# A change to a kernel

A Trainium2 kernel in raw Bass. Each change is traced through the code before it is run; then its result is given, and at the end why.

## The inputs

From the reference program:

~~~python
kernel_name = 'mk_xattn_ffn_d1_seqx_r2_7a18c0'
~~~

The reference program's inputs, by name, type and shape:

~~~text
x: float32 [16, 512, 512]
ctx_1024: float32 [16, 77, 512]
mask_Bx1xSxS2_ik0: int32 [16, 1, 512, 77]
L0_xattn_w_q: float32 [512, 512]
L0_xattn_b_q: float32 [512]
L0_xattn_w_k: float32 [512, 512]
L0_xattn_b_k: float32 [512]
L0_xattn_w_v: float32 [512, 512]
L0_xattn_b_v: float32 [512]
L0_xattn_w_out: float32 [512, 512]
L0_xattn_b_out: float32 [512]
L0_ffn_ln_gamma: float32 [512]
L0_ffn_ln_beta: float32 [512]
L0_ffn_fc1_q: int32 [512, 2048]
L0_ffn_fc1_scales: float32 [4, 2048]
L0_ffn_fc1_bias: float32 [2048]
L0_ffn_fc2_q: int32 [2048, 512]
L0_ffn_fc2_scales: float32 [16, 512]
L0_ffn_fc2_bias: float32 [512]
~~~

## The kernel

This version passes the check below. Parts that the changes do not touch are left out, as marked.

~~~python
from contextlib import ExitStack
import concourse.bass as bass
from concourse import mybir
F32 = mybir.dt.float32
F32R = mybir.dt.float32r
I32 = mybir.dt.int32
ALU = mybir.AluOpType
ACT = mybir.ActivationFunctionType
AX = mybir.AxisListType
P = 128
HI, LO = 0, 1
PASSES = ((HI, HI), (HI, LO), (LO, HI))
BATCH, SEQ, DM = 16, 512, 512
KEYS = 77
HEADS, DK = 16, 32
FF = 2048
EPS = 1e-5
ZERO_POINT = 128.0
SCALE = float(DK) ** -0.5
MASKED = -1.0e30
TT = SEQ // P
KT = DM // P
HG = P // DK
GK = HG * KEYS
NF = FF // P
CUTS = (0, 103, 206, GK)
CTX = BATCH * KEYS
# ... lines 28 to 34 stand in the diff
        for j in range(HG):
            a, b = max(CUTS[t], j * KEYS), min(CUTS[t + 1], (j + 1) * KEYS)
            if a < b:
                out.append((t, a - CUTS[t], a - j * KEYS, b - a, j))
    return out
def wait(eng, sem, value):
    if isinstance(value, int) and value <= 0:
        return
    eng.wait_ge(sem, value)
def by_parity(b, par):
    return b - par if par else b
def one(ap, b):
    return ap[b:b + 1] if isinstance(b, int) else ap[bass.ds(b, 1)]
def keys_and_values(nc, outer, ctxT, wT, b_k, b_v, k_dram, v_dram, w_q, w_o, k_diag, v_diag):
# ... lines 49 to 51 left out
    with ExitStack() as ctx:
        def sb(name, shape, dt=F32):
            return ctx.enter_context(nc.sbuf_tensor(name, shape, dt))
        def sem(name):
            return ctx.enter_context(nc.semaphore(name))
        raw = [sb(f"w_raw{i}", [P, KT, DM]) for i in range(2)]
        ctx_raw = [sb(f"ctx_raw{i}", [P, KT, CHUNK]) for i in range(2)]
        w_k = sb("w_k", [P, 2, KT, DM], F32R)
        w_v = sb("w_v", [P, 2, KT, DM], F32R)
        ctx_s = sb("ctx_split", [P, 2, KT, CTX], F32R)
        bk = sb("bk_col", [P, KT])
        bv = sb("bv_row", [P, DM])
        k_out = [sb(f"k_out{i}", [P, 2, CHUNK], F32R) for i in range(2)]
        v32 = [sb(f"v32_{i}", [P, DM]) for i in range(2)]
        v_out = [sb(f"v_out{i}", [P, 2, DM], F32R) for i in range(2)]
        bank = [ctx.enter_context(nc.psum_tensor(f"kv_bank{i}", [P, 512], F32)) for i in range(4)]
        split_to = [w_k, w_v, w_q, w_o]
        factor = [1.0, 1.0, SCALE, 1.0]
        w_in = [sem(f"w_in{i}") for i in range(4)]
        c_in = [sem(f"ctx_in{i}") for i in range(NC)]
        bias_in = sem("kv_bias_in")
        w_hi, w_lo = sem("kv_w_hi"), sem("kv_w_lo")
        c_hi, c_lo = sem("ctx_hi"), sem("ctx_lo")
        full = sem("kv_full")
        k_hi, k_lo = sem("k_hi"), sem("k_lo")
        v_sum, v_hi, v_lo = sem("v_sum"), sem("v_hi"), sem("v_lo")
        k_kept = [sem(f"k_kept{i}") for i in range(2)]
        v_kept = [sem(f"v_kept{i}") for i in range(2)]
        block = ctx.enter_context(nc.Block())
        NK = NC * KT
        @block.sync
        def _(sp):
            def load_w(i):
                sp.dma_start(raw[i % 2][:, :, :], wT[i].rearrange("(k p) n -> p k n", p=P)).then_inc(w_in[i], 16)
# ... lines 86 to 92 left out
            sp.dma_start(bv[:, :], b_v.partition_broadcast(P)).then_inc(bias_in, 16)
# ... lines 94 to 122 left out
        def _(act):
            def hi_w(i):
                act.wait_ge(w_in[i], 16)
                nc.scalar.activation(split_to[i][:, HI, :, :], raw[i % 2][:, :, :], ACT.Copy,
                                     scale=factor[i]).then_inc(w_hi, 1)
            def hi_ctx(c):
                act.wait_ge(c_in[c], 16)
                nc.scalar.activation(ctx_s[:, HI, :, c * CHUNK:(c + 1) * CHUNK], ctx_raw[c % 2][:, :, :],
                                     ACT.Copy).then_inc(c_hi, 1)
# ... lines 132 to 138 left out
            for n in range(NK):
# ... lines 140 to 143 left out
                nc.scalar.activation(k_out[n % 2][:, HI, :], bank[n % 4][:, 0:CHUNK], ACT.Identity,
                                     bias=bk[:, g:g + 1]).then_inc(k_hi, 1)
                if n in (4, 8):
                    hi_w(1 + n // 4)
            for r, (row, rows) in enumerate(ROWS):
# ... lines 149 to 151 left out
                nc.scalar.activation(v_out[r % 2][0:rows, HI, :], v32[r % 2][0:rows, :], ACT.Copy).then_inc(v_hi, 1)
        @block.vector
        def _(dve):
            def lo_w(i):
                dve.wait_ge(w_hi, i + 1)
                nc.vector.scalar_tensor_tensor(
                    out=split_to[i][:, LO, :, :], in0=raw[i % 2][:, :, :], scalar=factor[i],
                    in1=split_to[i][:, HI, :, :].bitcast(F32), op0=ALU.mult, op1=ALU.subtract).then_inc(w_lo, 1)
            def lo_ctx(c):
                dve.wait_ge(c_hi, c + 1)
                cols = slice(c * CHUNK, (c + 1) * CHUNK)
                nc.vector.tensor_tensor(ctx_s[:, LO, :, cols], ctx_raw[c % 2][:, :, :],
                                        ctx_s[:, HI, :, cols].bitcast(F32), ALU.subtract).then_inc(c_lo, 1)
# ... lines 165 to 170 left out
            for n in range(NK):
                g = n % KT
                dve.wait_ge(k_hi, n + 1)
                nc.vector.scalar_tensor_tensor(
                    out=k_out[n % 2][:, LO, :], in0=bank[n % 4][:, 0:CHUNK], scalar=bk[:, g:g + 1],
                    in1=k_out[n % 2][:, HI, :].bitcast(F32), op0=ALU.add, op1=ALU.subtract).then_inc(k_lo, 1)
                if n in (4, 8):
                    lo_w(1 + n // 4)
            def lo_v(r):
                rows = ROWS[r][1]
                dve.wait_ge(v_hi, r + 1)
                nc.vector.tensor_tensor(v_out[r % 2][0:rows, LO, :], v32[r % 2][0:rows, :],
                                        v_out[r % 2][0:rows, HI, :].bitcast(F32), ALU.subtract).then_inc(v_lo, 1)
            for r, (row, rows) in enumerate(ROWS):
                dve.wait_ge(full, NK + r + 1)
                wait(dve, v_lo, r - 1)
                nc.vector.tensor_tensor(v32[r % 2][0:rows, :], bank[(NK + r) % 4][0:rows, :], bv[0:rows, :],
                                        ALU.add).then_inc(v_sum, 1)
# ... lines 189 to 192 left out
        def _(pe):
            for n in range(NK):
# ... lines 195 to 201 left out
                for i, (s, m) in enumerate(PASSES):
                    for k in range(KT):
                        mm = nc.tensor.matmul(bank[n % 4][:, 0:CHUNK], w_k[:, s, k, g * P:(g + 1) * P],
                                              ctx_s[:, m, k, c * CHUNK:(c + 1) * CHUNK],
                                              start=(i == 0 and k == 0), stop=(i == 2 and k == KT - 1))
                mm.then_inc(full, 1)
            pe.wait_ge(w_lo, 2)
            for r, (row, rows) in enumerate(ROWS):
# ... lines 210 to 213 left out
                for i, (s, m) in enumerate(PASSES):
                    for k in range(KT):
                        mm = nc.tensor.matmul(bank[(NK + r) % 4][0:rows, :], ctx_s[:, s, k, row:row + rows],
# ... lines 217 to 241 left out
def attention(nc, x, mask, b_q, b_o, ident_dram, k_dram, v_dram, x2_dram, w_q, w_o, k_diag, v_diag):
    with ExitStack() as ctx:
        def sb(name, shape, dt=F32):
            return ctx.enter_context(nc.sbuf_tensor(name, shape, dt))
        def sem(name):
            return ctx.enter_context(nc.semaphore(name))
        ident = sb("ident", [P, P])
# ... lines 249 to 270 left out
        bias = sb("bias", [P, 2, TT, KEYS])
        score = ctx.enter_context(nc.psum_tensor("score", [P, TT, 512], F32))
        work = [ctx.enter_context(nc.psum_tensor(f"work{i}", [P, 512], F32)) for i in range(2)]
        tbank = [ctx.enter_context(nc.psum_tensor(f"tbank{i}", [P, 512], F32)) for i in range(2)]
        const_in = sem("const_in")
# ... lines 276 to 279 left out
        half_set, ln_own, var_done, rstd_done, ln_done, xn_done = (
            sem(n) for n in ("half_set", "ln_own", "var_done", "rstd_done", "ln_done", "xn_done"))
# ... lines 282 to 284 left out
        x_hi, q_hi, a_hi = sem("x_hi"), sem("q_hi"), sem("a_hi")
# ... lines 286 to 288 left out
        def run(eng, start, body, end):
            start()
            body(0, 0)
            body(1, 1)
            with eng.Fori(1, BATCH // 2 - 1) as pair:
                body(pair * 2, 0)
                body(pair * 2 + 1, 1)
            body(BATCH - 2, 0)
            body(LAST, 1)
            end()
        def exists(b):
            return not isinstance(b, int) or 0 <= b < BATCH
# ... lines 301 to 365 left out
            def end():
                store_x2(LAST - 1, 3)
                for t in range(TT):
                    load_res(LAST, t)
                for t in range(TT):
                    store_x2(LAST, t)
                for t in range(TT):
                    sp.wait_ge(x2_out[t], 16 * BATCH)
# ... lines 374 to 376 left out
            def finish_ln(b):
                if exists(b):
                    pool.wait_ge(var_done, b * 2 + 2)
                    wait(pool, xn_done, b * TT)
                    nc.gpsimd.tensor_tensor(rstd[:, :], var_eps[:, :], minus_half[:, :], ALU.pow).then_inc(rstd_done, 1)
                    pool.wait_ge(rstd_done, b + 1)
                    nc.gpsimd.tensor_tensor(shift[:, :], neg_mean[:, :], rstd[:, :], ALU.mult).then_inc(ln_done, 1)
# ... lines 384 to 410 left out
            def end():
                for t in range(TT):
                    add_bo(LAST, t)
# ... lines 414 to 455 left out
            def a_his(b, par, g):
                if exists(b):
                    act.wait_ge(work_full, ordinal(f"V{g}", b) + 1)
                    if g == 0 and exists(b - 2):
                        act.wait_ge(work_full, ordinal("O3", b - 2) + 1)
                    nc.scalar.activation(aT[:, par, HI, g, :], work[bank_of(f"V{g}", b)][:, :],
                                         ACT.Copy).then_inc(a_hi, 1)
# ... lines 463 to 498 left out
            def end():
                a_his(LAST, 1, 3)
            run(act, start, body, end)
        @block.vector
        def _(dve):
            def token_stats(b, tiles):
                if exists(b):
                    if tiles[0] == 0:
                        dve.wait_ge(x_in, b * 16 + 16)
                        wait(dve, ln_done, b)
                    for t in tiles:
                        nc.vector.bn_stats(stats[:, t, :], x_sb[:, t, :]).then_inc(ln_own, 1)
# ... lines 511 to 540 left out
            def a_los(b, par, g):
                if exists(b):
                    dve.wait_ge(a_hi, b * KT + (g + 1))
                    nc.vector.tensor_tensor(aT[:, par, LO, g, :], work[bank_of(f"V{g}", b)][:, :],
                                            aT[:, par, HI, g, :].bitcast(F32), ALU.subtract).then_inc(work_free, 1)
# ... lines 546 to 602 left out
            def body(b, par):
# ... lines 604 to 637 left out
            def end():
                project(LAST - 1, 3)
                a_los(LAST, 1, 3)
                for t in range(TT):
                    project(LAST, t)
            run(dve, start, body, end)
        @block.tensor
        def _(pe):
            def free_bank(what, b):
                wait(pe, work_free, ordinal(what, b) - 1)
                return work[bank_of(what, b)]
            def free_tile_bank(what, b):
                wait(pe, t_lo, ordinal(what, b) - 1)
                return tbank[bank_of(what, b)]
            def transpose_x(b, k):
                if exists(b):
                    if k == 0:
                        pe.wait_ge(xn_done, b * TT + TT)
                    to = free_tile_bank(f"A{k}", b)
                    for t in range(TT):
                        mm = nc.tensor.transpose(to[:, t * P:(t + 1) * P], x_sb[:, t, k * P:(k + 1) * P],
                                                 ident[:, :])
                    mm.then_inc(t_full, 1)
            def queries(b, g):
                if exists(b):
                    to = free_bank(f"Q{g}", b)
                    if g == 0:
                        pe.wait_ge(t_lo, ordinal("A3", b) + 1)
                    for i, (s, m) in enumerate(PASSES):
                        for k in range(KT):
                            mm = nc.tensor.matmul(to[:, :], w_q[:, s, k, g * P:(g + 1) * P], xT[:, m, k, :],
                                                  start=(i == 0 and k == 0), stop=(i == 2 and k == KT - 1))
                    mm.then_inc(work_full, 1)
            def scores(b, par, g):
                if exists(b):
                    pe.wait_ge(work_free, ordinal(f"Q{g}", b) + 1)
                    if g == 0:
                        pe.wait_ge(k_in[par], by_parity(b, par) * (8 * HG) + 16 * HG)
                    wait(pe, masked, b * KT + g)
                    for t in range(TT):
                        for i, (s, m) in enumerate(PASSES):
                            mm = nc.tensor.matmul(score[:, t, 0:GK], qT[:, g % 2, s, t * P:(t + 1) * P],
                                                  k_diag[:, par, m * KT + g, :], start=(i == 0), stop=(i == 2))
                    mm.then_inc(score_full, 1)
            def transpose_p(b, g, t):
                if t == 0:
                    pe.wait_ge(normed, b * KT + (g + 1))
                to = free_tile_bank(f"T{g}{t}", b)
                for tt in range(TT):
                    mm = nc.tensor.transpose(to[0:CUTS[t + 1] - CUTS[t], tt * P:(tt + 1) * P],
                                             prob[:, g, tt, CUTS[t]:CUTS[t + 1]], ident[:, :])
                mm.then_inc(t_full, 1)
            def weigh_values(b, par, g):
                if exists(b):
                    to = free_bank(f"V{g}", b)
                    pe.wait_ge(t_lo, ordinal(f"T{g}2", b) + 1)
                    if g == 0:
                        pe.wait_ge(v_in[par], (by_parity(b, par) + 2) * (8 * len(value_pieces())))
                    for t in range(3):
                        n = CUTS[t + 1] - CUTS[t]
                        for i, (s, m) in enumerate(PASSES):
                            mm = nc.tensor.matmul(to[:, :], v_diag[0:n, par, t, s * KT + g, :],
                                                  pT[0:n, g % 2, m, t, :],
                                                  start=(t == 0 and i == 0), stop=(t == 2 and i == 2))
                    mm.then_inc(work_full, 1)
            def project(b, par, t):
                if exists(b):
                    to = free_bank(f"O{t}", b)
                    if t == 0:
                        pe.wait_ge(work_free, ordinal("V3", b) + 1)
                    for i, (s, m) in enumerate(PASSES):
                        for g in range(KT):
                            mm = nc.tensor.matmul(to[:, :], aT[:, par, s, g, t * P:(t + 1) * P], w_o[:, m, g, :],
                                                  start=(i == 0 and g == 0), stop=(i == 2 and g == KT - 1))
                    mm.then_inc(work_full, 1)
            def start():
                pe.wait_ge(const_in, 48)
# ... lines 715 to 725 left out
            def body(b, par):
# ... lines 727 to 746 left out
                        weigh_values(b, par, g - 1)
            def end():
                project(LAST - 1, 0, 3)
                weigh_values(LAST, 1, 3)
                for t in range(TT):
                    project(LAST, 1, t)
            run(pe, start, body, end)
def feed_forward(nc, x2_dram, out, ident_dram, gamma, beta, q1, s1, b1, q2, s2, b2):
    with ExitStack() as ctx:
        def sb(name, shape, dt=F32):
# ... lines 757 to 779 stand in the diff
        carrier = sb("carrier3", [P, 2])
        h_scale, h_shift = rstds[:, 1, :], sb("h_shift", [P, TT])
        u_scale, u_shift = sb("u_scale", [P, TT]), sb("u_shift", [P, TT])
        y = sb("y", [P, 2, SEQ])
# ... lines 784 to 809 stand in the diff
            body(1, 1)
            with eng.Fori(1, BATCH // 2 - 1) as pair:
                body(pair * 2, 0)
                body(pair * 2 + 1, 1)
            body(BATCH - 2, 0)
            body(LAST, 1)
            end()
        def exists(b):
# ... lines 818 to 829 stand in the diff
                if exists(b):
                    if exists(b - 2):
                        sp.wait_ge(out_kept[par], by_parity(b, par) * (8 * TT))
                    sp.dma_start(x2[:, par, :, :], one(x2_dram, b).rearrange("o (t p) n -> (o p) t n", p=P)
                                 ).then_inc(x2_in[par], 16)
            def store(b, par):
                if exists(b):
                    for t in range(TT):
                        sp.wait_ge(out_ready, b * TT + (t + 1))
# ... lines 839 to 868 stand in the diff
                    store(b - 1, 1 - par)
                    load_x2(b + 1, 1 - par)
            def end():
                store(LAST, 1)
                for i in range(2):
                    sp.wait_ge(out_kept[i], 8 * TT * BATCH)
            run(sp, start, body, end)
        @block.gpsimd
        def _(pool):
            def residual(b, par):
                if exists(b):
                    for t in range(TT):
                        pool.wait_ge(r_done, b * TT + (t + 1))
                        nc.gpsimd.tensor_tensor(x2[:, par, t, :], x2[:, par, t, :], b2_half[:, :],
                                                ALU.add).then_inc(res_done, 1)
            def finish_ln(b):
                if exists(b):
                    pool.wait_ge(var_done, b * 3 + 3)
                    wait(pool, r_done, b * TT)
                    nc.gpsimd.tensor_tensor(rstds[:, :, :], var_eps[:, :, :], minus_half[:, :, :],
                                            ALU.pow).then_inc(rstd_done, 1)
                    pool.wait_ge(rstd_done, b + 1)
                    nc.gpsimd.tensor_tensor(h_shift[:, :], neg_mean[:, :], h_scale, ALU.mult).then_inc(ln_done, 1)
# ... lines 892 to 1001 stand in the diff
                        nc.vector.bn_aggr(mv[:, t, :], stats[:, t, :]).then_inc(own, 1)
                    mean, var = mv[:, :, 0], mv[:, :, 1]
                    dve.wait_ge(own, b * 8 + 8)
                    nc.vector.tensor_scalar(var_eps[:, 0, :], var, EPS, None, ALU.add).then_inc(var_done, 1)
# ... lines 1006 to 1081 stand in the diff
            def transpose_h(b, k):
# ... lines 1083 to 1119 stand in the diff
                    pe.wait_ge(w2_lo, f + 1)
                for t in range(TT):
                    if f == 0 and exists(b - 1):
                        pe.wait_ge(out_ready, b * TT + (t - 3))
                    for i, (s, m) in enumerate(PASSES):
                        mm = nc.tensor.matmul(acc[:, t, :], a[:, f % 2, s, t * P:(t + 1) * P], w2[:, m, f, :],
# ... lines 1126 to 1150 stand in the diff
              out):
    k_dram = nc.dram_tensor("k_kept_dram", (BATCH, P, 2, KT, KEYS), F32R, kind="Internal").ap()
    v_dram = nc.dram_tensor("v_kept_dram", (CTX, 2 * DM), F32R, kind="Internal").ap()
    x2_dram = nc.dram_tensor("x2_kept_dram", (BATCH, SEQ, DM), F32, kind="Internal").ap()
    with ExitStack() as ctx:
        w_q = ctx.enter_context(nc.sbuf_tensor("w_q", [P, 2, KT, DM], F32R))
        w_o = ctx.enter_context(nc.sbuf_tensor("w_o", [P, 2, KT, DM], F32R))
        k_diag = ctx.enter_context(nc.sbuf_tensor("k_diag", [P, 2, 2 * KT, GK], F32R))
        v_diag = ctx.enter_context(nc.sbuf_tensor("v_diag", [P, 2, 3, 2 * KT, P], F32R))
        keys_and_values(nc, ctx, ctxT, (wkT, wvT, wqT, woT), b_k, b_v, k_dram, v_dram, w_q, w_o, k_diag, v_diag)
        attention(nc, x, mask, b_q, b_o, ident, k_dram, v_dram, x2_dram, w_q, w_o, k_diag, v_diag)
    feed_forward(nc, x2_dram, out, ident, gamma, beta, q1, s1, b1, q2, s2, b2)
def kernel(x, ctx_1024, mask_Bx1xSxS2_ik0, L0_xattn_w_q, L0_xattn_b_q, L0_xattn_w_k, L0_xattn_b_k, L0_xattn_w_v,
           L0_xattn_b_v, L0_xattn_w_out, L0_xattn_b_out, L0_ffn_ln_gamma, L0_ffn_ln_beta, L0_ffn_fc1_q,
           L0_ffn_fc1_scales, L0_ffn_fc1_bias, L0_ffn_fc2_q, L0_ffn_fc2_scales, L0_ffn_fc2_bias):
    import numpy as np
    import concourse.bacc as bacc
    from concourse.bass_utils import run_bass_kernel_spmd
    def column(v):
        return np.asarray(v).reshape(-1, P).T
    arrays = {
        "x": x,
        "ctxT": np.asarray(ctx_1024).reshape(CTX, DM).T,
        "mask": np.asarray(mask_Bx1xSxS2_ik0).reshape(BATCH, SEQ, KEYS),
        "wqT": np.asarray(L0_xattn_w_q).T,
        "b_q": column(L0_xattn_b_q),
        "wkT": np.asarray(L0_xattn_w_k).T,
        "b_k": column(L0_xattn_b_k),
        "wvT": np.asarray(L0_xattn_w_v).T,
        "b_v": L0_xattn_b_v,
        "woT": np.asarray(L0_xattn_w_out).T,
        "b_o": L0_xattn_b_out,
        "identity": np.eye(P, dtype=np.float32),
# ... lines 1184 to 1190 stand in the diff
        "fc2_bias": L0_ffn_fc2_bias,
    }
    nc = bacc.Bacc("TRN2", target_bir_lowering=False, num_devices=1)
    given, args = {}, []
    for name, a in arrays.items():
        a = np.ascontiguousarray(a)
        given[f"in_{name}"] = a
        args.append(nc.dram_tensor(f"in_{name}", a.shape, mybir.dt.from_np(a.dtype), kind="ExternalInput").ap())
    out = nc.dram_tensor("out_x", (BATCH, SEQ, DM), F32, kind="ExternalOutput").ap()
    xattn_ffn(nc, *args, out)
    return run_bass_kernel_spmd(nc, [given], core_ids=[0]).results[0]["out_x"]
~~~

## The check

Each version is built for the chip and then run in the instruction-level simulator with its race detector on. The run must end, and the outputs must be finite and agree with the reference within bounds. A version can fail by a data race, a semaphore race, a deadlock, NaN or inf, wrong values, a read of memory that it has not written, or a refusal by the build. The simulator fills memory that was never written with NaN and refuses most reads of bytes that still belong to an earlier tile.

## Change 1, to the kernel above

~~~diff
--- before.py
+++ after.py
@@ -28,7 +28,7 @@
 CHUNK_B = 4
 CHUNK = CHUNK_B * KEYS
 LAST = BATCH - 1
-STAGED = 3
+LOADS = 4
 def value_pieces():
     out = []
     for t in range(3):
@@ -757,23 +757,22 @@
             return ctx.enter_context(nc.sbuf_tensor(name, shape, dt))
         def sem(name):
             return ctx.enter_context(nc.semaphore(name))
-        hT = [sb("hT0", [P, 2, KT, SEQ], F32R)]
-        stage_at = nc.sbuf_base
-        hT.append(sb("hT1", [P, 2, KT, SEQ], F32R))
-        h = sb("h", [P, TT, DM])
-        def staged(name, n, dt):
-            return [nc.alloc_sbuf_tensor_at(f"{name}{i}", [P, 512], dt, offset=stage_at + 2048 * (4 * i + n))
-                    for i in range(STAGED)]
-        q1_sb, q2_sb = staged("q1_sb", 0, I32), staged("q2_sb", 1, I32)
-        w1_f, w2_f = staged("w1_f", 2, F32), staged("w2_f", 3, F32)
-        w1 = sb("w1", [P, 2, KT, FF], F32R)
+        ident = sb("ident3", [P, P])
+        w1_at = nc.sbuf_base
+        w1 = sb("w1", [P, KT, FF], F32R)
+        w1_codes = nc.alloc_sbuf_tensor_at("w1_codes", [P, KT, FF], I32, offset=w1_at)
+        w2_at = nc.sbuf_base
         w2 = sb("w2", [P, 2, NF, DM], F32R)
-        ident = sb("ident3", [P, P])
+        w2_codes = nc.alloc_sbuf_tensor_at("w2_codes", [P, 2, NF, DM], I32, offset=w2_at)
+        w2_f = nc.alloc_sbuf_tensor_at("w2_f", [P, 2, NF, DM], F32, offset=w2_at)
+        hT = [sb(f"hT{i}", [P, 2, KT, SEQ], F32R) for i in range(2)]
         gam, bet = sb("gamma_col", [P, KT]), sb("beta_col", [P, KT])
-        b1_in = sb("b1_in", [P, NF])
-        b1_all, b1_half = sb("b1_all", [P, NF]), sb("b1_half", [P, NF])
+        s1_col = sb("s1_col", [P, KT, NF])
+        b1_col = sb("b1_col", [P, NF])
         b2_half = sb("b2_half", [P, DM])
         x2 = sb("x2", [P, 2, TT, DM])
+        h = sb("h", [P, TT, DM])
+        h_f = sb("h_f", [P, 2, SEQ])
         stats, mv = sb("stats3", [P, TT, 6]), sb("mv3", [P, TT, 2])
         var_eps, rstds = sb("var_eps3", [P, 2, TT]), sb("rstds", [P, 2, TT])
         neg_mean, minus_half = sb("neg_mean3", [P, TT]), sb("minus_half3", [P, 2, TT])
@@ -784,26 +783,26 @@
         th = sb("th", [P, 2, SEQ])
         a = sb("a", [P, 2, 2, SEQ], F32R)
         acc = ctx.enter_context(nc.psum_tensor("acc", [P, TT, 512], F32))
-        f_bank = [ctx.enter_context(nc.psum_tensor(f"f_bank{i}", [P, 512], F32)) for i in range(2)]
-        h_bank = [ctx.enter_context(nc.psum_tensor(f"h_bank{i}", [P, 512], F32)) for i in range(2)]
+        g_bank = [ctx.enter_context(nc.psum_tensor(f"g_bank{k}", [P, 512], F32)) for k in range(KT)]
         const_in, b2_done = sem("const_in3"), sem("b2_done")
-        w_in = [sem(f"w_in3_{i}") for i in range(STAGED)]
-        q_f, w_f, w1_hi, w1_lo, w2_hi, w2_lo = (sem(n) for n in ("q_f", "w_f", "w1_hi", "w1_lo", "w2_hi", "w2_lo"))
-        b1_full, b1_sum, b1_done = sem("b1_full"), sem("b1_sum"), sem("b1_done")
+        w_in = [sem(f"w_in3_{i}") for i in range(LOADS)]
+        w1_done, q_f, w_f, w2_hi, w2_lo = (sem(n) for n in ("w1_done", "q_f", "w_f", "w2_hi", "w2_lo"))
         x2_in = [sem(f"x2_in{i}") for i in range(2)]
         out_kept = [sem(f"out_kept{i}") for i in range(2)]
         half_set, own, var_done, rstd_done, ln_done = (
             sem(n) for n in ("half_set3", "ln_own3", "var_done3", "rstd_done3", "ln_done3"))
         h_done, r_done, res_done = sem("h_done"), sem("r_done"), sem("res_done")
-        h_full, h_hi, h_lo = sem("h_full"), sem("h_hi"), sem("h_lo")
-        f_full, th_done, y_done, a_done, a_hi, a_lo = (
-            sem(n) for n in ("f_full", "th_done", "y_done", "a_done", "a_hi3", "a_lo3"))
-        g_done, acc_full, out_ready = sem("g_done"), sem("acc_full"), sem("out_ready")
+        h_full, h_scaled, h_hi, h_lo = sem("h_full"), sem("h_scaled"), sem("h_hi"), sem("h_lo")
+        g_full, y_begun, added, th_done, a_done, a_hi, a_lo = (
+            sem(n) for n in ("g_full", "y_begun", "added", "th_done", "a_done", "a_hi3", "a_lo3"))
+        f2_done, acc_full, out_ready = sem("f2_done"), sem("acc_full"), sem("out_ready")
         block = ctx.enter_context(nc.Block())
         AHEAD = 2
-        IN_H = NF - 2
-        NEXT_LN = 3
-        NEXT_H = (6, 8, 10, 12)
+        ADDS = KT - 1
+        NEXT_STATS = {2: (0, 1), 3: (2, 3)}
+        NEXT_ROWS = {4: (0, 1), 5: (2, 3)}
+        NEXT_RES = {6: (0, 1), 7: (2, 3)}
+        NEXT_H = {8: 0, 9: 1, 11: 2, 13: 3}
         def run(eng, start, body, end):
             start()
             body(0, 0)
@@ -818,12 +817,8 @@
             return not isinstance(b, int) or 0 <= b < BATCH
         def first(b):
             return isinstance(b, int) and b == 0
-        def next_ln(b):
-            return NF - 4 if first(b) else NEXT_LN
-        def next_h(b, f):
-            if first(b):
-                return {NF - 2: (0, 1), NF - 1: (2, 3)}.get(f, ())
-            return (NEXT_H.index(f),) if f in NEXT_H else ()
+        def back(b, f, steps):
+            return (b, f - steps) if f >= steps else (b - 1, f - steps + NF)
         @block.sync
         def _(sp):
             def load_x2(b, par):
@@ -839,30 +834,24 @@
                         sp.dma_start(one(out, b)[:, t * P:(t + 1) * P, :].rearrange("o p n -> (o p) n"),
                                      x2[:, par, t, :]).then_inc(out_kept[par], 16)
             def load_w(f):
-                i = f % STAGED
-                if f >= STAGED:
-                    sp.wait_ge(w1_lo, f - STAGED + 1)
-                    sp.wait_ge(w2_lo, f - STAGED + 1)
-                    sp.wait_ge(b1_full, f - STAGED + 1)
-                elif f == STAGED - 1:
-                    sp.wait_ge(h_full, KT)
+                if f >= LOADS:
+                    sp.wait_ge(w2_lo, f - LOADS + 1)
                 cols = slice(f * P, (f + 1) * P)
-                sp.dma_start(q1_sb[i][:, :].rearrange("p (k n) -> p k n", n=P),
-                             q1.rearrange("(k p) n -> p k n", p=P)[:, :, cols]).then_inc(w_in[i], 16)
-                sp.dma_start(w1_f[i][:, :].rearrange("p (k n) -> p k n", n=P),
-                             s1[:, cols].partition_broadcast(P)).then_inc(w_in[i], 16)
-                sp.dma_start(q2_sb[i][:, :], q2[cols, :]).then_inc(w_in[i], 16)
-                sp.dma_start(w2_f[i][:, :], s2[f, :].partition_broadcast(P)).then_inc(w_in[i], 16)
+                sp.dma_start(w1_codes[:, :, cols], q1.rearrange("(k p) n -> p k n", p=P)[:, :, cols]
+                             ).then_inc(w_in[f % LOADS], 16)
+                sp.dma_start(w2_codes[:, LO, f, :], q2[cols, :]).then_inc(w_in[f % LOADS], 16)
+                sp.dma_start(w2_f[:, HI, f, :], s2[f, :].partition_broadcast(P)).then_inc(w_in[f % LOADS], 16)
             def start():
                 load_x2(0, 0)
                 load_w(0)
-                for to, of in ((ident, ident_dram), (gam, gamma), (bet, beta), (b1_in, b1)):
+                for to, of in ((ident, ident_dram), (gam, gamma), (bet, beta), (b1_col, b1)):
                     sp.dma_start(to[:, :], of).then_inc(const_in, 16)
+                sp.dma_start(s1_col[:, :, :], s1).then_inc(const_in, 16)
                 load_w(1)
                 sp.dma_start(b2_half[:, :], b2.partition_broadcast(P)).then_inc(const_in, 16)
                 load_w(2)
                 load_x2(1, 1)
-                for f in range(STAGED, NF):
+                for f in range(3, NF):
                     load_w(f)
             def body(b, par):
                 if not first(b):
@@ -892,110 +881,122 @@
                     nc.gpsimd.tensor_tensor(u_shift[:, :], neg_mean[:, :], rstds[:, 0, :], ALU.mult).then_inc(ln_done, 1)
                     nc.gpsimd.tensor_scalar(u_scale[:, :], rstds[:, 0, :], 1.0, None, ALU.add).then_inc(ln_done, 1)
             def dequantise(f):
-                i = f % STAGED
-                pool.wait_ge(w_in[i], 64 * (f // STAGED + 1))
-                for q in (q1_sb[i], q2_sb[i]):
-                    nc.gpsimd.tensor_scalar(q[:, :].bitcast(F32), q[:, :], -ZERO_POINT, None,
-                                            ALU.add).then_inc(q_f, 1)
-                for n, (q, w) in enumerate(((q1_sb[i], w1_f[i]), (q2_sb[i], w2_f[i]))):
-                    pool.wait_ge(q_f, 2 * f + n + 1)
-                    nc.gpsimd.tensor_tensor(w[:, :], q[:, :].bitcast(F32), w[:, :], ALU.mult).then_inc(w_f, 1)
+                cols = slice(f * P, (f + 1) * P)
+                pool.wait_ge(w_in[f % LOADS], 48 * (f // LOADS + 1))
+                nc.gpsimd.tensor_scalar(w1[:, :, cols], w1_codes[:, :, cols], -ZERO_POINT, None,
+                                        ALU.add).then_inc(w1_done, 1)
+                w = w2_f[:, LO, f, :]
+                nc.gpsimd.tensor_scalar(w, w2_codes[:, LO, f, :], -ZERO_POINT, None, ALU.add).then_inc(q_f, 1)
+                pool.wait_ge(q_f, f + 1)
+                nc.gpsimd.tensor_tensor(w, w, w2_f[:, HI, f, :], ALU.mult).then_inc(w_f, 1)
+            def h_los(b, par):
+                if exists(b):
+                    for k in range(KT):
+                        pool.wait_ge(h_hi, b * KT + (k + 1))
+                        nc.gpsimd.tensor_tensor(hT[par][:, LO, k, :], h_f[:, k % 2, :],
+                                                hT[par][:, HI, k, :].bitcast(F32), ALU.subtract).then_inc(h_lo, 1)
             def start():
                 nc.gpsimd.memset(minus_half[:, :, :], -0.5).then_inc(half_set, 1)
                 pool.wait_ge(half_set, 1)
                 finish_ln(0)
                 dequantise(0)
+                h_los(0, 0)
                 dequantise(1)
                 pool.wait_ge(b2_done, 1)
-                residual(0, 0)
             def body(b, par):
                 if first(b):
-                    for f in range(AHEAD, NF):
+                    for f in range(AHEAD, 2 * AHEAD):
                         dequantise(f)
-                finish_ln(b + 1)
+                    residual(0, 0)
+                    for f in range(2 * AHEAD, NF):
+                        dequantise(f)
+                        if f == 8:
+                            finish_ln(1)
+                else:
+                    finish_ln(b + 1)
                 residual(b + 1, 1 - par)
+                h_los(b + 1, 1 - par)
             run(pool, start, body, lambda: None)
         @block.scalar
         def _(act):
-            def make_h(b, par):
-                if exists(b):
-                    act.wait_ge(ln_done, b * 3 + 3)
-                    if exists(b - 1):
-                        act.wait_ge(h_full, b * KT)
-                    if isinstance(b, int) and b == 1:
-                        act.wait_ge(w1_lo, IN_H + 1)
-                        act.wait_ge(w2_lo, IN_H + 1)
-                        act.wait_ge(b1_full, IN_H + 1)
-                    for t in range(TT):
+            def make_h(b, par, tiles):
+                if exists(b):
+                    if tiles[0] == 0:
+                        act.wait_ge(ln_done, b * 3 + 3)
+                        if exists(b - 1):
+                            act.wait_ge(h_full, b * KT)
+                    for t in tiles:
                         nc.scalar.activation(h[:, t, :], x2[:, par, t, :], ACT.Identity,
                                              scale=rstds[:, 1, t:t + 1], bias=h_shift[:, t:t + 1]).then_inc(h_done, 1)
-            def make_r(b, par):
-                if exists(b):
-                    for t in range(TT):
+            def make_r(b, par, tiles):
+                if exists(b):
+                    for t in tiles:
                         act.wait_ge(h_done, b * TT + (t + 1))
                         nc.scalar.activation(x2[:, par, t, :], x2[:, par, t, :], ACT.Identity,
                                              scale=u_scale[:, t:t + 1], bias=u_shift[:, t:t + 1]).then_inc(r_done, 1)
             def h_his(b, par, k):
                 if exists(b):
                     act.wait_ge(h_full, b * KT + (k + 1))
-                    if isinstance(b, int) and b == 1:
-                        act.wait_ge(w1_lo, NF)
-                        act.wait_ge(w2_lo, NF)
-                        act.wait_ge(b1_full, NF)
-                    if exists(b - 2):
-                        act.wait_ge(f_full, (b - 1) * NF)
-                    nc.scalar.activation(hT[par][:, HI, k, :], h_bank[k % 2][:, :], ACT.Copy).then_inc(h_hi, 1)
+                    wait(act, h_lo, b * KT + (k - 1))
+                    nc.scalar.activation(h_f[:, k % 2, :], g_bank[k][:, :], ACT.Identity,
+                                         scale=gam[:, k:k + 1], bias=bet[:, k:k + 1]).then_inc(h_scaled, 1)
+                    act.wait_ge(h_scaled, b * KT + (k + 1))
+                    if k == 0 and exists(b - 2):
+                        act.wait_ge(g_full, (b - 1) * (NF * KT))
+                    nc.scalar.activation(hT[par][:, HI, k, :], h_f[:, k % 2, :], ACT.Copy).then_inc(h_hi, 1)
             def split_w(f):
-                act.wait_ge(w_f, 2 * f + 2)
-                for k in range(KT):
-                    nc.scalar.activation(w1[:, HI, k, f * P:(f + 1) * P], w1_f[f % STAGED][:, k * P:(k + 1) * P],
-                                         ACT.Copy, scale=gam[:, k:k + 1]).then_inc(w1_hi, 1)
-                nc.scalar.activation(w2[:, HI, f, :], w2_f[f % STAGED][:, :], ACT.Copy, scale=0.25).then_inc(w2_hi, 1)
-            def silu(b, f):
-                i = f % 2
+                act.wait_ge(w_f, f + 1)
+                nc.scalar.activation(w2[:, HI, f, :], w2_f[:, LO, f, :], ACT.Copy,
+                                     scale=0.25).then_inc(w2_hi, 1)
+            def begin(b, f):
                 n = b * NF + f
-                act.wait_ge(f_full, n + 1)
-                if first(b):
-                    act.wait_ge(b1_done, f + 1)
+                act.wait_ge(g_full, n * KT + 1)
                 wait(act, a_lo, n - 1)
-                nc.scalar.activation(th[:, i, :], f_bank[i][:, :], ACT.Tanh, scale=0.5,
-                                     bias=b1_half[:, f:f + 1]).then_inc(th_done, 1)
-                nc.scalar.activation(y[:, i, :], f_bank[i][:, :], ACT.Identity,
-                                     bias=b1_all[:, f:f + 1]).then_inc(y_done, 1)
+                nc.scalar.activation(y[:, f % 2, :], g_bank[0][:, :], ACT.Identity, scale=s1_col[:, 0, f:f + 1],
+                                     bias=b1_col[:, f:f + 1]).then_inc(y_begun, 1)
+            def tanh(b, f):
+                n = b * NF + f
+                act.wait_ge(added, (n + 1) * ADDS)
+                nc.scalar.activation(th[:, f % 2, :], y[:, f % 2, :], ACT.Tanh, scale=0.5).then_inc(th_done, 1)
             def a_his(b, f):
-                n = b * NF + f
-                act.wait_ge(a_done, n + 1)
-                wait(act, g_done, n - 1)
-                nc.scalar.activation(a[:, f % 2, HI, :], y[:, f % 2, :], ACT.Copy).then_inc(a_hi, 1)
+                if exists(b):
+                    n = b * NF + f
+                    act.wait_ge(a_done, n + 1)
+                    wait(act, f2_done, n - 1)
+                    nc.scalar.activation(a[:, f % 2, HI, :], y[:, f % 2, :], ACT.Copy).then_inc(a_hi, 1)
             def start():
-                act.wait_ge(const_in, 80)
-                make_h(0, 0)
+                act.wait_ge(const_in, 96)
+                make_h(0, 0, range(TT))
                 split_w(0)
                 for k in range(KT):
                     h_his(0, 0, k)
                 split_w(1)
-                make_r(0, 0)
+                make_r(0, 0, range(TT))
             def body(b, par):
                 for f in range(NF):
+                    begin(b, f)
+                    a_his(*back(b, f, 1))
                     if first(b) and f + AHEAD < NF:
                         split_w(f + AHEAD)
-                    silu(b, f)
-                    a_his(b, f)
-                    if f == next_ln(b) + 1:
-                        make_h(b + 1, 1 - par)
-                    if f == next_ln(b) + 2:
-                        make_r(b + 1, 1 - par)
-                    for k in next_h(b, f):
-                        h_his(b + 1, 1 - par, k)
-            run(act, start, body, lambda: None)
+                    if f - 1 in NEXT_H:
+                        h_his(b + 1, 1 - par, NEXT_H[f - 1])
+                    make_h(b + 1, 1 - par, NEXT_ROWS[f]) if f in NEXT_ROWS else None
+                    make_r(b + 1, 1 - par, NEXT_RES[f]) if f in NEXT_RES else None
+                    tanh(b, f)
+            def end():
+                a_his(LAST, NF - 1)
+            run(act, start, body, end)
         @block.vector
         def _(dve):
-            def layernorms(b, par):
-                if exists(b):
-                    dve.wait_ge(x2_in[par], by_parity(b, par) * 8 + 16)
-                    wait(dve, ln_done, b * 3)
-                    for t in range(TT):
+            def token_stats(b, par, tiles):
+                if exists(b):
+                    if tiles[0] == 0:
+                        dve.wait_ge(x2_in[par], by_parity(b, par) * 8 + 16)
+                        wait(dve, ln_done, b * 3)
+                    for t in tiles:
                         nc.vector.bn_stats(stats[:, t, :], x2[:, par, t, :]).then_inc(own, 1)
+            def layernorms(b):
+                if exists(b):
                     dve.wait_ge(own, b * 8 + 4)
                     nc.vector.tensor_copy(carrier[:, 1:2], carrier[:, 0:1])
                     for t in range(TT):
@@ -1006,76 +1007,69 @@
                     nc.vector.tensor_scalar(var_eps[:, 1, :], var, 1.0 + EPS, EPS * EPS,
                                             ALU.mult, ALU.add).then_inc(var_done, 1)
                     nc.vector.tensor_scalar(neg_mean[:, :], mean, -1.0, None, ALU.mult).then_inc(var_done, 1)
-            def h_los(b, par, k):
-                if exists(b):
-                    dve.wait_ge(h_hi, b * KT + (k + 1))
-                    nc.vector.tensor_tensor(hT[par][:, LO, k, :], h_bank[k % 2][:, :],
-                                            hT[par][:, HI, k, :].bitcast(F32), ALU.subtract).then_inc(h_lo, 1)
             def split_w(f):
-                i = f % STAGED
-                dve.wait_ge(w1_hi, KT * (f + 1))
-                for k in range(KT):
-                    ins = nc.vector.scalar_tensor_tensor(
-                        out=w1[:, LO, k, f * P:(f + 1) * P], in0=w1_f[i][:, k * P:(k + 1) * P],
-                        scalar=gam[:, k:k + 1], in1=w1[:, HI, k, f * P:(f + 1) * P].bitcast(F32),
-                        op0=ALU.mult, op1=ALU.subtract)
-                ins.then_inc(w1_lo, 1)
                 dve.wait_ge(w2_hi, f + 1)
-                nc.vector.scalar_tensor_tensor(out=w2[:, LO, f, :], in0=w2_f[i][:, :], scalar=0.25,
+                nc.vector.scalar_tensor_tensor(out=w2[:, LO, f, :], in0=w2_f[:, LO, f, :], scalar=0.25,
                                                in1=w2[:, HI, f, :].bitcast(F32),
                                                op0=ALU.mult, op1=ALU.subtract).then_inc(w2_lo, 1)
-            def finish_bias(f):
-                dve.wait_ge(b1_full, f + 1)
-                nc.vector.tensor_tensor(b1_all[:, f:f + 1], h_bank[f % 2][:, f:f + 1], b1_in[:, f:f + 1],
-                                        ALU.add).then_inc(b1_sum, 1)
-                dve.wait_ge(b1_sum, f + 1)
-                nc.vector.tensor_scalar(b1_half[:, f:f + 1], b1_all[:, f:f + 1], 0.5, None,
-                                        ALU.mult).then_inc(b1_done, 1)
+            def add_group(b, f, k):
+                n = b * NF + f
+                dve.wait_ge(g_full, n * KT + (k + 1))
+                if k == 1:
+                    dve.wait_ge(y_begun, n + 1)
+                else:
+                    dve.wait_ge(added, n * ADDS + (k - 1))
+                nc.vector.scalar_tensor_tensor(out=y[:, f % 2, :], in0=g_bank[k][:, :], scalar=s1_col[:, k, f:f + 1],
+                                               in1=y[:, f % 2, :], op0=ALU.mult, op1=ALU.add).then_inc(added, 1)
             def activate(b, f):
-                i, n = f % 2, b * NF + f
-                dve.wait_ge(th_done, n + 1)
-                dve.wait_ge(y_done, n + 1)
-                nc.vector.scalar_tensor_tensor(out=y[:, i, :], in0=th[:, i, :], scalar=1.0, in1=y[:, i, :],
-                                               op0=ALU.add, op1=ALU.mult).then_inc(a_done, 1)
-                dve.wait_ge(a_hi, n + 1)
-                nc.vector.tensor_tensor(a[:, i, LO, :], y[:, i, :], a[:, i, HI, :].bitcast(F32),
-                                        ALU.subtract).then_inc(a_lo, 1)
-            def outputs(b, par):
-                if exists(b):
-                    for t in range(TT):
+                if exists(b):
+                    dve.wait_ge(th_done, b * NF + (f + 1))
+                    nc.vector.scalar_tensor_tensor(out=y[:, f % 2, :], in0=th[:, f % 2, :], scalar=1.0,
+                                                   in1=y[:, f % 2, :], op0=ALU.add, op1=ALU.mult).then_inc(a_done, 1)
+            def a_los(b, f):
+                if exists(b):
+                    dve.wait_ge(a_hi, b * NF + (f + 1))
+                    nc.vector.tensor_tensor(a[:, f % 2, LO, :], y[:, f % 2, :], a[:, f % 2, HI, :].bitcast(F32),
+                                            ALU.subtract).then_inc(a_lo, 1)
+            def outputs(b, par, tiles):
+                if exists(b):
+                    for t in tiles:
                         if t < TT - 1:
                             dve.wait_ge(acc_full, b * (TT - 1) + (t + 1))
                         else:
-                            dve.wait_ge(g_done, b * NF + NF)
+                            dve.wait_ge(f2_done, b * NF + NF)
                         dve.wait_ge(res_done, b * TT + (t + 1))
                         nc.vector.tensor_tensor(x2[:, par, t, :], acc[:, t, :], x2[:, par, t, :],
                                                 ALU.add).then_inc(out_ready, 1)
             def start():
                 nc.vector.memset(carrier[:, 0:1], 0.0)
-                dve.wait_ge(const_in, 80)
-                layernorms(0, 0)
+                dve.wait_ge(const_in, 96)
+                token_stats(0, 0, range(TT))
+                layernorms(0)
                 nc.vector.tensor_scalar(b2_half[:, :], b2_half[:, :], 0.5, None, ALU.mult).then_inc(b2_done, 1)
                 split_w(0)
-                for k in range(KT):
-                    h_los(0, 0, k)
-                finish_bias(0)
                 split_w(1)
-                finish_bias(1)
             def body(b, par):
                 for f in range(NF):
+                    activate(*back(b, f, 1))
+                    if f == 2:
+                        outputs(b - 1, 1 - par, (0, 1))
+                    add_group(b, f, 1)
+                    a_los(*back(b, f, 1))
+                    if f == 2:
+                        outputs(b - 1, 1 - par, (2, 3))
+                    add_group(b, f, 2)
                     if first(b) and f + AHEAD < NF:
                         split_w(f + AHEAD)
-                    if f == 1:
-                        outputs(b - 1, 1 - par)
-                    activate(b, f)
-                    if f == next_ln(b):
-                        layernorms(b + 1, 1 - par)
-                    for k in next_h(b, f):
-                        h_los(b + 1, 1 - par, k)
-                    if first(b) and f + AHEAD < NF:
-                        finish_bias(f + AHEAD)
+                    add_group(b, f, 3)
+                    if f in NEXT_STATS:
+                        token_stats(b + 1, 1 - par, NEXT_STATS[f])
+                    if f == max(NEXT_STATS):
+                        layernorms(b + 1)
             def end():
-                outputs(LAST, 1)
+                activate(LAST, NF - 1)
+                a_los(LAST, NF - 1)
+                outputs(LAST, 1, range(TT))
             run(dve, start, body, end)
         @block.tensor
         def _(pe):
@@ -1083,37 +1077,31 @@
                 if exists(b):
                     if k == 0:
                         pe.wait_ge(h_done, b * TT + TT)
-                        if isinstance(b, int) and b == 1:
-                            pe.wait_ge(b1_done, NF)
-                    wait(pe, h_lo, b * KT + (k - 1))
                     for t in range(TT):
-                        mm = nc.tensor.transpose(h_bank[k % 2][:, t * P:(t + 1) * P], h[:, t, k * P:(k + 1) * P],
+                        mm = nc.tensor.transpose(g_bank[k][:, t * P:(t + 1) * P], h[:, t, k * P:(k + 1) * P],
                                                  ident[:, :])
                     mm.then_inc(h_full, 1)
-            def beta_bias(f):
-                pe.wait_ge(w_f, 2 * f + 1)
-                if f < 2:
-                    pe.wait_ge(h_lo, KT - 1 + f)
+            def group_used(b, f, k):
+                if k == 0:
+                    wait(pe, y_begun, b * NF + (f + 1))
                 else:
-                    pe.wait_ge(b1_sum, f - 1)
-                for k in range(KT):
-                    mm = nc.tensor.matmul(h_bank[f % 2][:, f:f + 1], w1_f[f % STAGED][:, k * P:(k + 1) * P],
-                                          bet[:, k:k + 1], start=(k == 0), stop=(k == KT - 1))
-                mm.then_inc(b1_full, 1)
+                    wait(pe, added, (b * NF + f) * ADDS + k)
             def fc1(b, par, f):
-                n = b * NF + f
                 if f == 0:
                     pe.wait_ge(h_lo, b * KT + KT)
                 if first(b):
-                    pe.wait_ge(w1_lo, f + 1)
-                wait(pe, y_done, n - 1)
-                for i, (s, m) in enumerate(PASSES):
-                    for k in range(KT):
-                        mm = nc.tensor.matmul(f_bank[f % 2][:, :], w1[:, s, k, f * P:(f + 1) * P],
-                                              hT[par][:, m, k, :],
-                                              start=(i == 0 and k == 0), stop=(i == 2 and k == KT - 1))
-                mm.then_inc(f_full, 1)
+                    pe.wait_ge(w1_done, f + 1)
+                for k in range(KT):
+                    group_used(*back(b, f, 1), k)
+                    if f and NEXT_H.get(f - 1) == k and exists(b + 1):
+                        pe.wait_ge(h_scaled, (b + 1) * KT + (k + 1))
+                    for part in (HI, LO):
+                        mm = nc.tensor.matmul(g_bank[k][:, :], w1[:, k, f * P:(f + 1) * P], hT[par][:, part, k, :],
+                                              start=(part == HI), stop=(part == LO))
+                    mm.then_inc(g_full, 1)
             def fc2(b, f):
+                if not exists(b):
+                    return
                 n = b * NF + f
                 pe.wait_ge(a_lo, n + 1)
                 if first(b):
@@ -1126,25 +1114,20 @@
                                               start=(f == 0 and i == 0), stop=(f == NF - 1 and i == 2))
                     if f == NF - 1 and t < TT - 1:
                         mm.then_inc(acc_full, 1)
-                mm.then_inc(g_done, 1)
+                mm.then_inc(f2_done, 1)
             def start():
-                pe.wait_ge(const_in, 80)
+                pe.wait_ge(const_in, 96)
                 for k in range(KT):
                     transpose_h(0, k)
-                beta_bias(0)
-                beta_bias(1)
             def body(b, par):
                 for f in range(NF):
                     fc1(b, par, f)
-                    if f:
-                        fc2(b, f - 1)
-                    elif exists(b - 1):
-                        fc2(b - 1, NF - 1)
-                    if first(b) and f + AHEAD < NF:
-                        beta_bias(f + AHEAD)
-                    for k in next_h(b, f):
-                        transpose_h(b + 1, k)
+                    fc2(*back(b, f, 2))
+                    if f in NEXT_H and exists(b + 1):
+                        group_used(b, f, NEXT_H[f])
+                        transpose_h(b + 1, NEXT_H[f])
             def end():
+                fc2(LAST, NF - 2)
                 fc2(LAST, NF - 1)
             run(pe, start, body, end)
 def xattn_ffn(nc, x, ctxT, mask, wqT, b_q, wkT, b_k, wvT, b_v, woT, b_o, ident, gamma, beta, q1, s1, b1, q2, s2, b2,
@@ -1184,7 +1167,7 @@
         "gamma": column(L0_ffn_ln_gamma),
         "beta": column(L0_ffn_ln_beta),
         "fc1_q": L0_ffn_fc1_q,
-        "fc1_scales": L0_ffn_fc1_scales,
+        "fc1_scales": np.asarray(L0_ffn_fc1_scales).reshape(KT, NF, P).transpose(2, 0, 1),
         "fc1_bias": column(L0_ffn_fc1_bias),
         "fc2_q": L0_ffn_fc2_q,
         "fc2_scales": L0_ffn_fc2_scales,
~~~

### Trace

1. Hunks in order.
 - `STAGED` becomes `LOADS = 4`.
 - SBUF: `w1` loses its hi/lo axis. `w1_codes`, `w2_codes` and `w2_f` alias the weights. New: `s1_col`, `b1_col`, `h_f`.
 - PSUM: `acc` (4 banks) and `g_bank` (4 banks). New semaphores `w1_done`, `h_scaled`, `g_full`, `y_begun`, `added`, `f2_done`.
 - sync: `load_w` issues three DMAs of 16 each.
 - gpsimd: `dequantise` in place, and `h_los` moves here.
 - scalar: `h_his` makes `h_f`; `begin`/`tanh` replace `silu`.
 - vector: `add_group`; `activate`, `a_los` and `outputs` are delayed.
 - tensor: `fc1` per K group, `fc2` two steps back, `transpose_h` into `g_bank[k]`.
 - host: `fc1_scales` is transposed.

2. Space per partition. `ident` 512; `w1` 4·2048·4 = 32768; `w2` 2·16·512·4 = 65536; `hT` 2·16384 = 32768; gam/bet 32; `s1_col` 256; `b1_col` 64; `b2_half` 2048; `x2` 16384; `h` 8192; `h_f` 4096; `y` 4096; `th` 4096; `a` 8192; small items under 1 KiB. The total is about 180,000 bytes, well below 208 KiB. PSUM: 4+4 banks = 8, which fits exactly. `alloc_sbuf_tensor_at` at `nc.sbuf_base` was already used by the passing code just before the covering `sb` call; here each base is also read just before its `sb`.

3. Host scale layout. fc1 scales reshaped (KT, NF, P) and transposed (2,0,1) give [P, KT, NF]: `s1_col[p,k,f]` is the scale of group k, output column f·128+p. The old code read `s1[:, cols]` with K rows of FF, so the shapes match. The output of `fc1` has FF columns on partitions, so a per-partition scalar is correct. The DMA `s1_col[:, :, :], s1` is contiguous on both sides.

4. const_in: ident, gam, bet, b1_col, s1_col and b2_half = 6·16 = 96, and every waiter uses 96. w_in: slot f%4 receives 48 per load, and the wait is 48·(f//4+1). Load f+4 on the same semaphore waits `w2_lo >= f+1`, which follows w2_hi, w_f and therefore the dequantise wait. No increments mix.

5. Aliasing in dequantise. `w1_codes` int32 is read and `w1` F32R written at the same address and width, elementwise: the in-place pattern used before through bitcast. Codes minus 128 are small integers, exact in F32R, so one `w1` part suffices. `w2_codes[LO]` becomes `w2_f[LO]` in place, then is multiplied by `w2_f[HI]` after `q_f >= f+1`. ACT then writes `w2[HI]` from `w2_f[LO]` after `w_f`; HI scales are dead. DVE writes `w2[LO]` in place from `w2_f[LO]` after `w2_hi`. PE waits `w2_lo, f+1`. Does ACT's write to HI race with Pool's read of HI? `w_f` is on that Pool read. Closed. Is F32R output by GpSimd `tensor_scalar` legal? The passing code wrote F32R from ACT and DVE; the Trainium skill does not say otherwise for GpSimd, and `h_los` does the same.

6. Mathematics. `h_f` = gam·h^T + bet, split hi/lo; group product times scale, plus b1. y = sum + b1; th = tanh(y/2); (th+1)·y = 2·silu. The old version used w2 scale 0.25 and the same 2·silu, with the residual also carrying its own form; unchanged.

7. Startup order. Pool: finish_ln(0), dequantise(0), h_los(0), dequantise(1), b2_done. ACT: make_h, split_w(0) (w_f 1), h_his k=0..3, split_w(1), make_r. `h_his` k=2 waits `h_lo >= 1` and Pool is in h_los by then. DVE: stats, b2, split_w(0), split_w(1): w2_hi 2 needs w_f 2, from Pool dequantise(1) after h_los. PE: transposes k=0..3 into four banks need no waits. No circle. Does `finish_ln(0)` wait on r_done 0? It is skipped.

8. Body b=0, f=0. PE fc1: h_lo 4, w1_done 1; group_used(back(0,0,1)) = (-1,15): k=0 waits y_begun 0, skipped; k≥1 waits (-1)·3+k = -2,-1,0, skipped. g_full 4. `fc2(-1,14)` does not exist. ACT: begin waits g_full 1, then y_begun 1; a_his(-1) none; split_w(2) waits w_f 3: Pool has dequantise(2) next, needing only loads. tanh waits added 3. DVE: add_group(0,0,1) waits g_full 2 and y_begun 1; k=2 waits added 1; split_w(2); k=3 waits added 2. Then f=1: DVE activate(0,0) waits th_done 1; fine. a_los(0,0) comes after add_group(0,1,1), which needs y_begun 2; ACT begin(0,1) comes before a_his(0,0). Begin(0,1) waits a_lo 0. Fine. Begin(n) writes y[n%2] after a_lo n-1, meaning a_los(n-2) done; th is covered by the same wait, since activate(n-2) precedes it.

9. Do any banks collide? g_bank[0] at f+1 is written by PE after y_begun for f; bank k after `added` n·3+k, where add_group k is the k-th. Correct. a[f%2] HI is rewritten after f2_done n-1, meaning fc2(n-2) completed; LO follows a_hi. PE order: fc2(n-2) is issued after fc1(n); fc1(n) needs added of n-1; fc2(n-2) needs a_lo n-1. a_los(n-2) runs on DVE in step n-1. a_his(n-1) runs at step n after begin(n), needing fc2(n-3), issued at PE step n-1. Fine.

10. Transposes. At f=8, PE: group_used(b,8,0) waits y_begun n+1, transposes h(b+1) into bank 0, then fc1(b,9) k=0 waits h_scaled (b+1)·4+1. ACT: at f=9 begin(b,9) comes FIRST and waits `g_full >= (9)·4+1` = 37, which needs fc1(b,9) k=0, which waits h_scaled from h_his(b+1,k=0). ACT issues h_his when `f - 1 in NEXT_H`, i.e. at f=9, after begin(b,9). Is the wait in fc1 active at f=9? `if f and NEXT_H.get(f - 1) == k`: NEXT_H.get(8) = 0 == k, exists(1) true. So PE waits h_scaled 5 before its g_bank[0] matmul at f=9, while ACT waits g_full 37 before h_his. g_full after f=8 is 36; the 37th increment is the matmul of k=0, f=9.

11. Can another path release this? h_scaled is incremented only in h_his. Its calls are start (k=0..3, giving 4) and body after `begin`. ACT at f=8: f-1=7 is not in NEXT_H. So h_scaled stays 4, and PE needs 5. g_full increments only in fc1. ACT is an in-order queue, so `begin` blocks h_his. For k=0 the wait cycle is firm. For k=1 at f=9→10, begin needs only k=0's g_full, so that shape would pass; only k=0 closes the circle.

12. Is everything before f=9 of b=0 reachable? make_h(1) at f=4 waits ln_done 6; Pool does finish_ln(1) after dequantise(8), where var_done 6 comes from layernorms(1) at DVE f=3. Pool's residual(0,0) needs r_done, set at start. ACT split_w(6) at f=4 precedes make_h; DVE's split_w keeps w2_lo moving so loads up to 8 arrive: load 8 needs w2_lo 5, i.e. split_w(4) at f=2. Reachable. x2 par 1 is loaded early. Thus execution reaches f=9, or stalls earlier; either way it stops.

13. Weighing: nothing before f=9 gives a race or a refusal, while the PE/ACT circle at block 0, f=9, k=0 holds on every schedule. The forecast is a hang: tensor waits `h_scaled >= 5`, scalar waits `g_full >= 37`.

Verdict before the run: it deadlocks (chance of passing: 4 in 100).

### Result

The version deadlocked.

~~~text
DeadlockException: Deadlock detected!
simulate(): machine quiescent with 32 timeline(s) still parked — deadlock:
  core 0 I-5171: parked on SemWait { wait: SyncWait { sync_type: semaphore, id: 173, ant_name: Some("w2_lo"), wait_mode: sem_ge_imm, wait_value: Some(12), wait_reg: None }, receive_overhead_ns: 0 }
  core 0 I-5421: parked on SemWait { wait: SyncWait { sync_type: semaphore, id: 168, ant_name: Some("w_in3_3"), wait_mode: sem_ge_imm, wait_value: Some(192), wait_reg: None }, receive_overhead_ns: 35 }
  core 0 I-5712: parked on SemWait { wait: SyncWait { sync_type: semaphore, id: 190, ant_name: Some("g_full"), wait_mode: sem_ge_imm, wait_value: Some(37), wait_reg: None }, receive_overhead_ns: 4 }
  core 0 I-7075: parked on SemWait { wait: SyncWait { sync_type: semaphore, id: 190, ant_name: Some("g_full"), wait_mode: sem_ge_imm, wait_value: Some(38), wait_reg: None }, receive_overhead_ns: 11 }
[cut]
~~~

## Trying a fix

Step 10 found it: `g_full` 37 is scalar's `begin(0, 9)`, 38 is vector's `add_group(0, 9, 1)`, and tensor's `h_scaled` 5 falls in the cut part. A repair must issue `h_his` before `begin`; dropping tensor's wait would let fc1 overwrite the transpose.

~~~diff
--- before.py
+++ after.py
@@ -975,10 +975,10 @@
             def body(b, par):
                 for f in range(NF):
+                    if f - 1 in NEXT_H:
+                        h_his(b + 1, 1 - par, NEXT_H[f - 1])
                     begin(b, f)
                     a_his(*back(b, f, 1))
                     if first(b) and f + AHEAD < NF:
                         split_w(f + AHEAD)
-                    if f - 1 in NEXT_H:
-                        h_his(b + 1, 1 - par, NEXT_H[f - 1])
                     make_h(b + 1, 1 - par, NEXT_ROWS[f]) if f in NEXT_ROWS else None
                     make_r(b + 1, 1 - par, NEXT_RES[f]) if f in NEXT_RES else None
~~~

At f=9 `h_his` now needs only the transpose of step 8, whose waits rest on earlier steps, so `h_scaled` reaches 5 and `fc1` proceeds. The new risk is at f=12, where scalar waits `h_lo >= 5` before `begin`; Pool gets there after `dequantise(15)`, which needs `w2_lo >= 12` from f=9. That closes no circle. Counts and space are unchanged, but later blocks have not yet been run. Chance of passing: 87 in 100.

The patched version passed the check.

The patched version ran to the end, so every trip and block completed with values in bounds and no race reported; it was not run on a chip. The order cures the circle. "A repair must issue `h_his` before `begin`" is too wide: by step 11 only k=0 needs it. Moving k=1 to 3 too makes `begin` at f=12 and f=14 wait behind Pool's `h_los`. By the code, a call right after the previous trip's `tanh` is the same order in scalar's queue.

## Why change 1 failed

Where a lent bank's next fill waits for the drain, the drain has to come ahead of any wait, in the draining engine's queue, that rests on that fill. Before the change transposes used `h_bank` and `fc1` used `f_bank`, so `fc1` did not wait for `h_his` to free its bank.

ACT is strict FIFO, by the Trainium skill's page on PSUM. By the code a chip would hang too (not run): no timing satisfies both waits.

The trace in hindsight. Step 10 decided it, and step 11 closed the other exits. Step 12's "or stalls earlier" was a hedge; the message settles that f=9 was reached. Its account of the loads holds as well, since the patched version finishes all of them. Step 7's "need no waits" is true of the banks alone: the first transpose waits for `h_done` 4. Step 5 left the F32R output of GpSimd `tensor_scalar` open; the patched version keeps that operand, so the build and the simulator accept it. Step 11's claim that k=1 would pass in the old order follows from the code but was not run.

To carry over. When a PSUM bank is lent to another use between two fills, check that the engine draining it issues the drain before any wait of its own that rests on the next fill, directly or through another engine; compare the in-order queues at the first trip that uses the loan.
